# Attention finishing (sum over neighbours, scaling, ELU, residual, statistics) moved one pipeline step later on the vector, scalar and tensor engines

A Trainium2 kernel in raw Bass, reviewed for correctness before it was run.

## The reference

~~~python
import numpy as np
import jax
import jax.numpy as jnp
def _softmax(x, axis=-1):
    return jax.nn.softmax(x, axis=axis)
def _gelu(x):
    return jax.nn.gelu(x, approximate=True)
def _silu(x):
    return jax.nn.silu(x)
def _sigmoid(x):
    return jax.nn.sigmoid(x)
def _layernorm(x, axis=-1, eps=1e-05):
    m = jnp.mean(x, axis=axis, keepdims=True)
    v = jnp.var(x, axis=axis, keepdims=True)
    return (x - m) / jnp.sqrt(v + eps)
def _scatter_add(tgt, idx, src, axis=0):
    return tgt.at[idx].add(src)
def _segment_sum(src, seg, n):
    return jax.ops.segment_sum(src, seg, n)
kernel_name = 'mk_adj_preln_d2_adj_r2_d2f1ac'
def setup_inputs(seed: int=0):
    np.random.seed(seed)
    _w = jnp.asarray
    def _rec_inputs():
        import jax
        import jax.numpy as jnp
        _gk = jax.random.key(seed)
        x = -0.000929 + 1 * jax.random.normal(jax.random.fold_in(_gk, 1), (8192, 128), jnp.float32)
        _a = jax.random.bernoulli(jax.random.fold_in(_gk, 2), 0.000976562, (8192, 8192))
        adj = _a.astype(jnp.int32)
        return (x, adj)
    x, adj = _rec_inputs()
    def _L0_gnn_setup():
        import jax, jax.numpy as jnp
        import numpy as np
        N = 4096
        D_IN = 128
        D_OUT = 128
        ALPHA = 0.2
        NEG = -9000000000000000.0
        key = jax.random.key(seed)
        k1, k2, k3, k4 = jax.random.split(key, 4)
        input = jax.random.normal(k1, (N, D_IN), dtype=jnp.float32)
        adj = jax.random.randint(k2, (N, N), 0, 2, dtype=jnp.int32)
        lim_w = 1.414 * np.sqrt(6.0 / (D_IN + D_OUT))
        W = jax.random.uniform(k3, (D_IN, D_OUT), jnp.float32, -lim_w, lim_w)
        lim_a = 1.414 * np.sqrt(6.0 / (2 * D_OUT + 1))
        a = jax.random.uniform(k4, (2 * D_OUT, 1), jnp.float32, -lim_a, lim_a)
        return {'input': input, 'adj': adj, 'W': W, 'a': a}
    _L0_gnn_all = _L0_gnn_setup()
    _L0_gnn_in = {k: v for k, v in _L0_gnn_all.items() if k in ('W', 'a')}
    del _L0_gnn_all
    def _L1_gnn_setup():
        import jax, jax.numpy as jnp
        import numpy as np
        N = 4096
        IN_F = 128
        OUT_F = 128
        ALPHA = 0.2
        NEG_INF = -9000000000000000.0
        key = jax.random.key(seed)
        k1, k2, k3, k4 = jax.random.split(key, 4)
        h = jax.random.normal(k1, (N, IN_F), dtype=jnp.float32)
        adj = jax.random.randint(k2, (N, N), 0, 2, dtype=jnp.int32)
        W = jax.random.normal(k3, (IN_F, OUT_F), dtype=jnp.float32) * (1.0 / np.sqrt(IN_F))
        limit = 1.414 * np.sqrt(6.0 / (2 * OUT_F + 1))
        a = jax.random.uniform(k4, (2 * OUT_F, 1), dtype=jnp.float32, minval=-limit, maxval=limit)
        return {'h': h, 'adj': adj, 'W': W, 'a': a}
    _L1_gnn_all = _L1_gnn_setup()
    _L1_gnn_in = {k: v for k, v in _L1_gnn_all.items() if k in ('W', 'a')}
    del _L1_gnn_all
    return {'x': x, 'adj': adj, 'L0_gnn_W': _L0_gnn_in['W'], 'L0_gnn_a': _L0_gnn_in['a'], 'L1_gnn_W': _L1_gnn_in['W'], 'L1_gnn_a': _L1_gnn_in['a']}
def reference(x, adj, L0_gnn_W, L0_gnn_a, L1_gnn_W, L1_gnn_a):
    import jax
    import jax.numpy as jnp
    def _L0_gnn_ref(input, adj, W, a):
        import jax, jax.numpy as jnp
        import numpy as np
        N = 4096
        D_IN = 128
        D_OUT = 128
        ALPHA = 0.2
        NEG = -9000000000000000.0
        h = input @ W
        a1 = a[:D_OUT, 0]
        a2 = a[D_OUT:, 0]
        e = (h @ a1)[:, None] + (h @ a2)[None, :]
        e = jnp.where(e > 0, e, ALPHA * e)
        e = jnp.where(adj > 0, e, NEG)
        attention = jax.nn.softmax(e, axis=1)
        h_prime = attention @ h
        return jax.nn.elu(h_prime)
    def _L1_gnn_ref(h, adj, W, a):
        import jax, jax.numpy as jnp
        import numpy as np
        N = 4096
        IN_F = 128
        OUT_F = 128
        ALPHA = 0.2
        NEG_INF = -9000000000000000.0
        Wh = h @ W
        a1 = a[:OUT_F, 0]
        a2 = a[OUT_F:, 0]
        s1 = Wh @ a1
        s2 = Wh @ a2
        e = jax.nn.leaky_relu(s1[:, None] + s2[None, :], negative_slope=ALPHA)
        masked = jnp.where(adj > 0, e, NEG_INF)
        attention = jax.nn.softmax(masked, axis=1)
        h_prime = attention @ Wh
        return jax.nn.elu(h_prime)
    h = jnp.maximum(_layernorm(x, axis=-1), 0.0)
    x = x + _L0_gnn_ref(h, adj, L0_gnn_W, L0_gnn_a)
    h = jnp.maximum(_layernorm(x, axis=-1), 0.0)
    x = x + _L1_gnn_ref(h, adj, L1_gnn_W, L1_gnn_a)
    return x
_drawn_inputs = setup_inputs
def setup_inputs(seed=0):
    import zlib
    import numpy as np
    out = dict(_drawn_inputs(seed))
    spreads = {}
    factors = {}
    for name, (base, spread) in spreads.items():
        noise = np.random.default_rng([zlib.crc32(name.encode()), seed]).standard_normal(out[name].shape)
        drawn = base * np.exp(spread * noise) if base else spread * noise
        out[name] = jnp.asarray(drawn.astype(out[name].dtype))
    for name, factor in factors.items():
        out[name] = (out[name] * factor).astype(out[name].dtype)
    return out
~~~

## The kernel before

This version passed the check below.

Parts that the change does not touch are left out, as marked.

~~~python
from contextlib import ExitStack, contextmanager
import concourse.bass as bass
from concourse import mybir
P = 128
ALPHA = 0.2
NEG = -9000000000000000.0
EPS = 1e-5
ALU = mybir.AluOpType
ACT = mybir.ActivationFunctionType
F32 = mybir.dt.float32
BF16 = mybir.dt.bfloat16
I32 = mybir.dt.int32
U32 = mybir.dt.uint32
AX_X = mybir.AxisListType.X
D = 128
S2, S1 = D, D + 1
AUG = D + 2
ONE = D + 2
ROW = D + 4
CAND = 8
SLOTS = 32
DEG, OWN = SLOTS, SLOTS + 1
OWN_X = SLOTS + 4
OWN_S1 = OWN_X + D
REC = OWN_X + ROW
CW = 2048
BW = 512
BANKS = 2
W4 = 4
GROUPS = 4
LAG = 4
LOW = 256
def weights_stage(nc, const, W_dram, a_dram):
    L = len(W_dram)
    ident, waug = const["ident"], const["waug"]
    with ExitStack() as ctx:
        w_t = ctx.enter_context(nc.sbuf_tensor("w_t", [P, L, D], F32))
        a21 = ctx.enter_context(nc.sbuf_tensor("a21", [P, L, 2], F32))
        ps_t = ctx.enter_context(nc.psum_tensor("ps_wt", [P, L, D], F32))
        ps_a = ctx.enter_context(nc.psum_tensor("ps_wa", [P, L, 2], F32))
# ... lines 41 to 76 left out
def signal(nc, const, name):
    const["signals"].append(nc.alloc_semaphore(name))
# ... lines 79 to 86 left out
def node_transform(nc, const, layer, x_dram, table, self_rows, s2_line, only_if=None):
    N = x_dram.shape[0]
    tag = "" if only_if is None else "again"
    Q = 4
    STEPS = N // (Q * P)
# ... lines 92 to 96 left out
    with ExitStack() as ctx:
        def sb(name, shape):
            return ctx.enter_context(nc.sbuf_tensor(f"{name}{tag}{layer}", shape, F32))
# ... lines 100 to 112 left out
        ps_h = [ctx.enter_context(nc.psum_tensor(f"ps_h{b}_{tag}{layer}", [P, Q, P], F32)) for b in range(2)]
        ps_w = [ctx.enter_context(nc.psum_tensor(f"ps_w{b}_{tag}{layer}", [P, Q, 256], F32)) for b in range(2)]
# ... lines 115 to 119 left out
        ps_l = [ctx.enter_context(nc.psum_tensor(f"ps_l{b}_{tag}{layer}", [P, Q * P], F32)) for b in range(2)]
# ... lines 121 to 223 left out
def dense_attention(nc, const, layer, table, s2_line, adj, x_dram, dst, only_if=None):
    N = x_dram.shape[0]
    NB = N // P
    CW = 2048
    NCH = N // CW
    EW = 512
    NE = N // EW
    KQ = EW // P
    BIG = -2.0 * NEG
# ... lines 233 to 237 left out
    with ExitStack() as ctx:
        def sb(name, shape, dt=F32):
            return ctx.enter_context(nc.sbuf_tensor(f"{name}{layer}", shape, dt))
# ... lines 241 to 258 left out
        ps_t = [ctx.enter_context(nc.psum_tensor(f"d_pst{b}_{layer}", [P, KQ, P], F32)) for b in range(2)]
        ps_o = ctx.enter_context(nc.psum_tensor(f"d_pso_{layer}", [P, ONE + 1], F32))
# ... lines 261 to 278 left out
        C_STEP = 4 * NCH
# ... lines 280 to 294 left out
        def _(dve):
            with when(dve, only_if):
# ... lines 297 to 300 left out
                with dve.Fori(0, NB) as t:
                    dve.wait_ge(e_free, t + 1)
                    for c in range(NCH):
                        ec = e[:, c * CW:(c + 1) * CW]
                        nc.vector.tensor_scalar(ec, s2b[:, c * CW:(c + 1) * CW], wh[:, bass.ds(t, 1), S1], None, ALU.add).then_inc(step, 1)
                        dve.wait_ge(step, C_STEP * t + 4 * c + 1)
                        nc.vector.scalar_tensor_tensor(ec, ec, ALPHA, ec, ALU.mult, ALU.max).then_inc(step, 1)
                        dve.wait_ge(adj_loaded[c], 16 * t + 16)
                        nc.vector.tensor_scalar(pen[:], adj_in[:, c, :], 0, BIG, ALU.is_gt, ALU.mult).then_inc(step, 1)
                        dve.wait_ge(step, C_STEP * t + 4 * c + 3)
                        dve.sem_inc(adj_free, 1)
                        nc.vector.scalar_tensor_tensor(ec, pen[:], NEG, ec, ALU.add, ALU.min).then_inc(step, 1)
                        dve.wait_ge(step, C_STEP * t + 4 * c + 4)
                        op = nc.vector.reduce_max(mx[:, c:c + 1], ec, AX_X)
                        op.then_inc(maxed, 1)
                    dve.wait_ge(maxed, (NCH + 1) * t + NCH)
                    nc.vector.tensor_reduce(neg_max[:], mx[:], AX_X, ALU.max, negate=True).then_inc(maxed, 1)
                    for c in range(NE):
                        dve.wait_ge(turned, NE * t + c + 1)
                        nc.vector.tensor_copy(p_t[:, c % 2], ps_t[c % 2][:]).then_inc(kept, 1)
                    dve.wait_ge(summed, t + 1)
                    nc.vector.reciprocal(rden[:], ps_o[:, ONE:ONE + 1]).then_inc(o_step, 1)
                    dve.wait_ge(o_step, 2 * t + 1)
                    nc.vector.tensor_scalar(o[:], ps_o[:, 0:D], rden[:, 0:1], None, ALU.mult).then_inc(o_step, 1)
                    dve.wait_ge(o_step, 2 * t + 2)
                    nc.vector.tensor_scalar(low[:], o[:], 0.0, None, ALU.min).then_inc(low_ready, 1)
                    dve.wait_ge(x_loaded, 16 * t + 16)
                    nc.vector.scalar_tensor_tensor(res[:], o[:], 0.0, x_in[:], ALU.max, ALU.add).then_inc(x_free, 1)
                    dve.wait_ge(x_free, t + 2)
                    dve.wait_ge(ex_ready, t + 1)
                    dve.wait_ge(stored, 16 * t + 16)
                    nc.vector.scalar_tensor_tensor(fin[:], ex[:], -1.0, res[:], ALU.add, ALU.add).then_inc(fin_ready, 1)
        @block.scalar
        def _(act):
            with when(act, only_if):
                act.sem_inc(e_free, 1)
                with act.Fori(0, NB) as t:
                    act.wait_ge(maxed, (NCH + 1) * t + NCH + 1)
                    for c in range(NE):
                        act.wait_ge(turned, NE * t + c + 1 - 2) if c >= 2 else None
                        nc.scalar.activation(p_row[:, c % 2, :], e[:, c * EW:(c + 1) * EW], ACT.Exp,
                                             bias=neg_max[:, 0:1]).then_inc(exped, 1)
                    act.wait_ge(exped, NE * t + NE)
                    act.sem_inc(e_free, 1)
                    act.wait_ge(low_ready, t + 1)
                    nc.scalar.activation(ex[:], low[:], ACT.Exp).then_inc(ex_ready, 1)
        @block.tensor
        def _(pe):
            with when(pe, only_if):
                pe.wait_ge(resident, 32)
                def product(t, c):
# ... lines 352 to 355 left out
                    if c == NE - 1:
                        op.then_inc(summed, 1)
                with pe.Fori(0, NB) as t:
                    for c in range(NE):
# ... lines 360 to 366 left out
def signals(nc, stage, names):
    return {n: nc.alloc_semaphore(f"{n}_{stage}") for n in names}
# ... lines 369 to 371 left out
def constants_stage(nc, const, N):
    NT = N // P
    GT = NT // GROUPS
# ... lines 375 to 377 left out
    with ExitStack() as ctx:
        col_high = ctx.enter_context(nc.sbuf_tensor("col_high", [1, N], BF16))
# ... lines 380 to 392 left out
        def _(pool):
# ... lines 394 to 398 left out
            nc.gpsimd.affine_select(out=lift[:], in_=lift[:], compare_op=ALU.not_equal, fill=float(N),
                                    base=0, pattern=[[-1, P]], channel_multiplier=1).then_inc(drawn, 1)
            nc.gpsimd.affine_select(out=after[:], in_=ones_bf[:], compare_op=ALU.is_ge, fill=0.0,
                                    base=0, pattern=[[-1, P]], channel_multiplier=1).then_inc(drawn, 1)
            nc.gpsimd.iota(const["falling"][:], [[-1, SLOTS]], base=SLOTS - 1, channel_multiplier=0,
                           allow_small_or_imprecise_dtypes=True).then_inc(drawn, 1)
# ... lines 405 to 415 left out
def pipeline_stage(nc, const, stage, x, adj, table, self_rows, records, out, scan=None, transform=False,
                   order=None, attend=None, lin=None, close=False):
    N = adj.shape[0]
    NT = N // P
    GT = NT // GROUPS
    NCH = N // CW
    BPC = CW // BW
    HPC = BPC // BANKS
    HALVES = N // BW // BANKS
    NBLK = N // BW
    ROUNDS = SLOTS // CAND
    OPS = 2 * ROUNDS + 1
    BIG = -2.0 * NEG
    FAR = float(1 << 20)
    Q = 4
    STEPS = max(c for c in (GT if scan is not None or transform else 0,
# ... lines 432 to 434 left out
    AN = attend[2] if attend else 0
    M0, MSKIP = lin[0:2] if lin else (0, 0)
    MN = lin[2] if lin else 0
# ... lines 438 to 451 left out
                  "relued", "multiplied", "row_ready", "row_free", "stored0", "stored1"]
    if order is not None:
        names += ["own_loaded", "ids_drawn", "o_step", "member_ready", "counted", "ranked", "rec_scattered",
                  "rec_loaded", "counts_ready"]
    if attend:
        names += ["gathered0", "gathered1", "near_ready", "idx_ready", "step", "max_ready", "exp_ready", "p_ready",
                  "parts_ready", "summed", "o_ready", "low_ready", "ex_ready", "fin_ready", "taken_ready", "taken_step"]
    if lin or (attend and layer == 1):
        names += ["out_scattered0", "out_scattered1", "out_free"]
    if lin:
        names += ["l_rooted", "l_inverted", "l_normed", "l_named", "l_turned", "l_relued", "l_multiplied", "l_ready"]
    if transform or close:
        names += ["h_summed", "h_widened", "averaged", "mean_ready"]
# ... lines 465 to 467 left out
    S = lambda n: s[n]
    with ExitStack() as ctx:
        def sb(name, shape, dt=F32):
            return ctx.enter_context(nc.sbuf_tensor(f"{name}_{stage}", shape, dt))
# ... lines 472 to 512 left out
            o = sb("o", [P, D])
            low = sb("low", [P, D])
            ex = sb("ex", [P, D])
            res = sb("res", [P, D])
            fin = sb("fin", [P, 2, D])
            st = sb("st", [P, 6])
        if lin or attend:
            out_idx = sb("out_idx", [P, 2], U32)
        if lin:
            std_all = sb("std_all", [P, MN])
            x_hat1 = sb("x_hat1", [P, 2, D])
            h_t1 = sb("h_t1", [P, D])
        if transform or close:
# ... lines 526 to 530 left out
        FIRST = max(2, LAG if order is not None else 0, ASKIP + 2 if attend else 0, MSKIP + 2 if lin else 0)
        LAST = min([STEPS] + [AN] * (attend is not None) + [MN] * (lin is not None)) - 2
        def steps(engine, body):
# ... lines 534 to 542 left out
            for i in range(hi, STEPS // 2):
                pair(i, 2 * i)
        def attends(at):
            return attend is not None and ASKIP <= at < AN
        def lins(at):
            return lin is not None and MSKIP <= at < MN
        @block.sync
        def _(sp):
            if order is not None:
                sp.dma_start(rec_f[:, :, OWN_X:REC], by_tile(self_rows)[:, order * GT:(order + 1) * GT, :]).then_inc(S("own_loaded"), 16)
            def near_is_there(step, b):
                got = sp.value_load(taken_of[0:1, bass.ds(step + A0, 1)], min_val=16, max_val=16 * SLOTS * NT)
# ... lines 555 to 574 left out
            if attend:
                sp.wait_ge(S("taken_ready"), 1)
            steps(sp, body)
            if scan is not None and attend:
                near_is_there(STEPS - 1, 1)
        @block.gpsimd
        def _(pool):
# ... lines 582 to 593 left out
            def order_records():
# ... lines 595 to 597 left out
                for t in range(GT):
                    pool.indirect_dma_start(records, bass.IndirectOffsetOnAxis(ap=rank_i[:, t:t + 1], axis=0),
                                            rec[:, t, :], None, bounds_check=N - 1, oob_is_err=False).then_inc(S("rec_scattered"), 16)
            def load_records():
                pool.wait_ge(S("counts_ready"), 1)
# ... lines 603 to 605 left out
            def gather(step, i, b):
                here = step - ASKIP
                count = pool.value_load(count_of[0:1, bass.ds(step + A0, 1)], min_val=0, max_val=SLOTS)
                pool.wait_ge(S("idx_ready"), here + 1)
                pool.nop(nofuse=True)
                pool.wait_ge(S("parts_ready"), here + 1)
                pool.nop(nofuse=True)
                def one(k):
                    pool.indirect_dma_start(near[b][:, k, :], None, table[layer], bass.IndirectOffsetOnAxis(ap=idx[b][:, k:k + 1], axis=0),
                                            bounds_check=N - 1, oob_is_err=False).then_inc(S(f"gathered{b}"), 16)
                def slots_from(k):
                    with pool.If(count > k):
# ... lines 618 to 624 left out
            def scatter(step, i, b, skip):
                here = step - skip
                if lin:
                    pool.wait_ge(S("l_named"), here + 1)
                    pool.nop(nofuse=True)
                    pool.wait_ge(S("l_ready"), 2 * here + 2)
                    dst, src = table[1], lin_rows[:, b, :]
                else:
                    pool.wait_ge(S("fin_ready"), 2 * here + 2)
                    dst, src = out, fin[:, b, :]
                pool.nop(nofuse=True)
                pool.indirect_dma_start(dst, bass.IndirectOffsetOnAxis(ap=out_idx[:, b:b + 1], axis=0),
                                        src, None, bounds_check=N - 1, oob_is_err=False).then_inc(S(f"out_scattered{b}"), 16)
            def scattered(step, i, b, skip):
                pool.wait_ge(S(f"out_scattered{b}"), 16 * (i - skip // 2) + 16)
# ... lines 640 to 645 left out
            if order is not None:
                nc.gpsimd.iota(rec[:, :, OWN:OWN + 1], [[P, GT]], base=order * GT * P, channel_multiplier=1).then_inc(S("ids_drawn"), 1)
            if puts:
                pool.sem_inc(S("out_free"), 2)
# ... lines 650 to 675 left out
        def _(dve):
# ... lines 677 to 679 left out
            def listing(n, step, b):
# ... lines 681 to 683 left out
                if n == 0:
                    dve.wait_ge(S("picked"), 2 + HALVES * step)
                    nc.vector.reduce_max(crowded[:, bass.ds(step, 1)], cand[:, b, :, CAND - 1], AX_X).then_inc(S("listed"), 1)
                elif n == OPS - 1:
                    dve.wait_ge(S("listed"), at)
                    nc.vector.tensor_copy(keys[:, bass.ds(step, 1), :].rearrange("p o k -> p (o k)"), top[:]).then_inc(S("listed"), 1)
                else:
# ... lines 691 to 694 left out
                    if m % 2 == 0:
                        nc.vector.max(best, left).then_inc(S("listed"), 1)
                    else:
                        nc.vector.match_replace(rest[:, m // 2 % 2, :], best, left, imm_value=-2.0 * N).then_inc(S("listed"), 1)
            def transforming(n, step, i, b):
                if n in (0, 1):
                    if n == 0:
                        dve.wait_ge(S(f"x_loaded{b}"), 16 * i + 16)
                    for q in (2 * n, 2 * n + 1):
                        nc.vector.bn_stats(stats[:, q, :], x_in[:, b, q, 0:D]).then_inc(S("stat"), 1)
                elif n in (2, 3):
                    dve.wait_ge(S("stat"), Q * step + 2 * (n - 1))
                    dve.nop(nofuse=True)
                    for q in (2 * n - 4, 2 * n - 3):
                        nc.vector.bn_aggr(mv[:, q, :], stats[:, q, :]).then_inc(S("aggr"), 1)
                elif n == 6:
                    dve.wait_ge(S("rooted"), step + 1)
# ... lines 712 to 714 left out
                    dve.wait_ge(S("turned"), step + 1)
                    for q in (2 * n - 14, 2 * n - 13):
                        op = nc.vector.tensor_scalar(x_hat[:, q, :], x_in[:, b, q, 0:D], mv[:, q, 0:1], rstd[:, q:q + 1],
                                                     ALU.subtract, ALU.mult)
                    if n == 8:
                        op.then_inc(S("normed"), 1)
            OWN_STEPS = 10 if layer == 0 else 8
            def attending(n, step, i, b, at):
                here = step - ASKIP
                done = OWN_STEPS * here
                a = step + A0
                deg = all_f[:, bass.ds(a, 1), DEG:DEG + 1].rearrange("p o d -> p (o d)")
                own_s1 = all_f[:, bass.ds(a, 1), OWN_S1:OWN_S1 + 1].rearrange("p o d -> p (o d)")
                own_x = all_f[:, bass.ds(a, 1), OWN_X:OWN_X + D].rearrange("p o d -> p (o d)")
                if n == 0:
                    dve.wait_ge(S("near_ready"), here + 1)
                    nc.vector.tensor_scalar(e[:], near[b][:, :, S2], own_s1, None, ALU.add).then_inc(S("step"), 1)
                    nc.vector.tensor_scalar(pen[:], slot[:], deg, BIG, ALU.is_lt, ALU.mult).then_inc(S("step"), 1)
                elif n == 1:
                    dve.wait_ge(S("step"), done + 1)
                    nc.vector.scalar_tensor_tensor(e[:], e[:], ALPHA, e[:], ALU.mult, ALU.max).then_inc(S("step"), 1)
                elif n == 2:
                    dve.wait_ge(S("step"), done + 3)
                    nc.vector.scalar_tensor_tensor(e[:], pen[:], NEG, e[:], ALU.add, ALU.min).then_inc(S("step"), 1)
                elif n == 3:
                    dve.wait_ge(S("step"), done + 4)
                    nc.vector.tensor_reduce(neg_max[:], e[:], AX_X, ALU.max, negate=True).then_inc(S("max_ready"), 1)
                elif n == 4:
                    nc.vector.tensor_scalar(alone[:], deg, 0.0, None, ALU.is_equal).then_inc(S("step"), 1)
                elif n == 5:
                    dve.wait_ge(S("exp_ready"), here + 1)
                    dve.wait_ge(S("step"), done + 5)
                    nc.vector.scalar_tensor_tensor(p[:], slot[:], deg, p_all[:], ALU.is_lt, ALU.mult, accum_out=den[:]).then_inc(S("p_ready"), 1)
                elif n == 6:
                    dve.wait_ge(S("p_ready"), here + 1)
                    nc.vector.tensor_scalar(den[:], den[:], alone[:, 0:1], None, ALU.add).then_inc(S("step"), 1)
                elif n == 7:
                    dve.wait_ge(S("step"), done + 6)
                    nc.vector.reciprocal(rden[:], den[:]).then_inc(S("step"), 1)
                elif n == 10:
                    if at + 2 < AN:
                        indices(step + 2, b, at)
                elif n == 12:
                    dve.wait_ge(S("summed"), here + 2)
                    dve.wait_ge(S("step"), done + 7)
                    nc.vector.tensor_scalar(o[:], ps_o[:, 0:D], rden[:, 0:1], None, ALU.mult).then_inc(S("o_ready"), 1)
                elif n == 13:
                    dve.wait_ge(S("o_ready"), here + 2)
                    if layer == 1:
                        dve.wait_ge(S("out_free"), here + 1)
                        nc.vector.tensor_copy(out_idx[:, b:b + 1], rec_all[:].bitcast(U32)[:, bass.ds(a, 1), OWN:OWN + 1].rearrange("p o d -> p (o d)")).then_inc(S("fin_ready"), 1)
                    nc.vector.scalar_tensor_tensor(res[:], o[:], 0.0, own_x, ALU.max, ALU.add).then_inc(S("step"), 1)
                elif n == 14:
                    dve.wait_ge(S("ex_ready"), here + 1)
                    dve.wait_ge(S("step"), done + 8)
                    dst = fin[:, b, :] if layer == 1 else own_x
                    nc.vector.scalar_tensor_tensor(dst, ex[:], -1.0, res[:], ALU.add, ALU.add).then_inc(S("fin_ready"), 1)
                elif n == 15 and layer == 0:
                    dve.wait_ge(S("fin_ready"), here + 1)
                    dve.nop(nofuse=True)
                    nc.vector.bn_stats(st[:], own_x).then_inc(S("step"), 1)
                elif n == 16 and layer == 0:
                    dve.wait_ge(S("step"), done + 9)
                    dve.nop(nofuse=True)
                    nc.vector.bn_aggr(mv_all[:, bass.ds(a, 1), :].rearrange("p o d -> p (o d)"), st[:]).then_inc(S("step"), 1)
            def indices(step, b, at):
                if order is not None and at is not None and at + 2 == LAG:
                    dve.wait_ge(S("rec_loaded"), 16)
                nc.vector.tensor_copy(idx[b][:], rec_all[:].bitcast(U32)[:, bass.ds(step + A0, 1), 0:SLOTS].rearrange("p o k -> p (o k)")).then_inc(S("idx_ready"), 1)
            def normalizing(n, step, b):
                here = step - MSKIP
                m = step + M0
                if n == 8:
                    dve.wait_ge(S("l_turned"), here + 1)
                    dve.wait_ge(S("out_free"), here + 1)
                    own_x = all_f[:, bass.ds(m, 1), OWN_X:OWN_X + D].rearrange("p o d -> p (o d)")
                    mean = mv_all[:, bass.ds(m, 1), 0:1].rearrange("p o d -> p (o d)")
                    nc.vector.tensor_copy(out_idx[:, b:b + 1], rec_all[:].bitcast(U32)[:, bass.ds(m, 1), OWN:OWN + 1].rearrange("p o d -> p (o d)")).then_inc(S("l_named"), 1)
                    nc.vector.tensor_scalar(x_hat1[:, b, :], own_x, mean, rstd_all[:, bass.ds(m, 1)], ALU.subtract, ALU.mult).then_inc(S("l_normed"), 1)
            def order_rows():
                chain = [0]
# ... lines 796 to 814 left out
                link(nc.vector.reduce_sum(rank[:], upto_own[:].rearrange("p (c t) -> p t c", t=GT), AX_X))
                nc.vector.tensor_scalar(rank_i[:], rank[:], float(order * GT * P), None, ALU.add).then_inc(S("ranked"), 1)
                link(nc.vector.tensor_tensor(above[:], upto[0:1, :].rearrange("p (c t) -> p t c", t=GT)[:, GT - 1:GT, 0:SLOTS - 1].to_broadcast([1, GT, SLOTS - 1]),
                                             const["first_row"][:].unsqueeze(2).to_broadcast([1, GT, SLOTS - 1]), ALU.is_gt))
# ... lines 819 to 827 left out
            def take():
# ... lines 829 to 833 left out
                for b in range(2):
                    nc.vector.tensor_tensor_scan(taken_sum[0:1, b:n:2], const["one"][0:1, :].to_broadcast([1, n // 2]),
                                                 taken[0:1, b:n:2], 0.0, ALU.mult, ALU.add).then_inc(ts, 1)
                dve.wait_ge(ts, 3)
                nc.vector.tensor_copy(taken_of[0:1, lo:hi], taken_sum[0:1, 0:n]).then_inc(S("taken_ready"), 1)
            if transform:
                nc.vector.memset(rows[:], 1.0).then_inc(S("padded"), 1)
# ... lines 841 to 852 left out
            def body(step, i, b, at):
                for n in range(17):
                    if scan is not None and n < NBLK:
                        if n % BANKS == 0:
                            h = n // BANKS
                            dve.wait_ge(S("keyed"), HALVES * step + h + 1)
                            dve.nop(nofuse=True)
                        op = nc.vector.max(cand[:, b, n, :], ps_keys[h % 2][:, n % BANKS, :])
                        if n % BANKS == BANKS - 1:
                            op.then_inc(S("picked"), 1)
                    if scan is not None and n < OPS:
                        listing(n, step, 1 - b)
                    if transform:
                        transforming(n, step, i, b)
                    if attends(at):
                        attending(n, step, i, b, at)
                    elif n == 10 and attend and ASKIP <= at + 2 < AN:
                        indices(step + 2, b, at)
                    if lins(at):
                        normalizing(n, step, b)
            steps(dve, body)
            if scan is not None:
                for n in range(OPS):
                    listing(n, STEPS, 1)
            if transform or close:
                dve.wait_ge(S("relued" if transform else "l_relued"), GT if transform else MN - MSKIP + 1)
                width = GT if transform else NT
                nc.vector.reduce_sum(h_sum[:], h_sums[:, 0:width], AX_X).then_inc(S("h_summed"), 1)
                dve.wait_ge(S("h_summed"), 1)
                nc.vector.tensor_copy(h_sum_wide[:], h_sum[:].to_broadcast([P, P])).then_inc(S("h_widened"), 1)
                dve.wait_ge(S("averaged"), 1)
                nc.vector.tensor_scalar(mean_wh[:], ps_o[:, 0:D], 1.0 / N, None, ALU.mult).then_inc(S("mean_ready"), 1)
            if close:
                nc.vector.reduce_max(flag[:], const["over"][:], AX_X).then_inc(S("flagged"), 1)
# ... lines 887 to 889 left out
        def _(act):
            if lin:
                nc.scalar.activation(std_all[:, MSKIP:MN], mv_all[:, M0 + MSKIP:M0 + MN, 1], ACT.Sqrt, bias=eps[:, 0:1]).then_inc(S("l_rooted"), 1)
            if scan is not None:
                act.sem_inc(S("edge_ready"), NCH)
# ... lines 895 to 899 left out
                    sign(0, c)
            if attend:
                act.wait_ge(S("taken_ready"), 1)
                if order is not None:
                    act.wait_ge(S("counts_ready"), 1)
                act.sem_inc(S("parts_ready"), 2)
            def body(step, i, b, at):
                def next_sign(c):
                    if scan is not None and at + 1 < GT:
                        act.wait_ge(S("keyed"), HALVES * step + HPC * (c + 1))
                        sign(step + 1, c)
                here = step - ASKIP
                there = step - MSKIP
                a, m = step + A0, step + M0
                if attends(at):
                    act.wait_ge(S("max_ready"), here + 1)
                    nc.scalar.activation(p_all[:], e[:], ACT.Exp, bias=neg_max[:, 0:1]).then_inc(S("exp_ready"), 1)
                if transform:
                    act.wait_ge(S("aggr"), Q * step + Q)
                    nc.scalar.activation(std[:], mv[:, :, 1], ACT.Sqrt, bias=eps[:, 0:1]).then_inc(S("rooted"), 1)
                next_sign(0)
                if attends(at):
                    count = act.value_load(count_of[0:1, bass.ds(a, 1)], min_val=0, max_val=SLOTS)
                    act.wait_ge(S("p_ready"), here + 1)
                    act.wait_ge(S("summed"), here + 1)
                    def weigh(k):
                        for j in range(k, k + W4):
                            nc.scalar.activation(parts[:, j, :], near[b][:, j, 0:D], ACT.Copy, scale=p[:, j:j + 1])
                        if k + W4 < SLOTS:
                            with act.If(count > k + W4):
                                weigh(k + W4)
                    weigh(0)
                    nc.scalar.activation(base[:], mean_wh[:], ACT.Copy, scale=alone[:, 0:1]).then_inc(S("parts_ready"), 1)
                next_sign(1)
                if attends(at):
                    act.wait_ge(S("o_ready"), here + 2)
                    nc.scalar.activation(low[:], o[:], ACT.Relu, scale=-1.0).then_inc(S("low_ready"), 1)
                    act.wait_ge(S("low_ready"), here + 1)
                    nc.scalar.activation(ex[:], low[:], ACT.Exp, scale=-1.0).then_inc(S("ex_ready"), 1)
                if NCH > 2:
                    next_sign(2)
                if lins(at):
                    act.wait_ge(S("l_turned"), there + 3)
                    act.wait_ge(S("l_multiplied"), there + 1)
                    nc.scalar.activation(h_t1[:], ps_lin[:, 0, 0:D], ACT.Relu, accum_out=h_sums[:, bass.ds(m, 1)]).then_inc(S("l_relued"), 1)
                if transform:
                    act.wait_ge(S("turned"), step + 2)
                    nc.scalar.activation(h_t[:], ps_h[:].rearrange("p (q n) -> p q n", q=Q), ACT.Relu, accum_out=h_sums[:, bass.ds(step, 1)]).then_inc(S("relued"), 1)
                if NCH > 3:
                    next_sign(3)
# ... lines 950 to 956 left out
                    wide = ps_lin[:].rearrange("p a (h w) -> p (a h) w", w=256)
                    act.wait_ge(S("multiplied"), step + 1)
                    act.wait_ge(S("row_free"), step + 1)
                    nc.scalar.activation(rows[:, b, :, 0:AUG], wide[:, :, 0:AUG], ACT.Copy).then_inc(S("row_ready"), 1)
                    nc.scalar.activation(x_in[:, b, :, D:D + 1], wide[:, :, S1:S1 + 1], ACT.Copy).then_inc(S("row_ready"), 1)
            steps(act, body)
        @block.tensor
        def _(pe):
            if order is not None:
                flat = member[:].rearrange("p c t -> p (c t)")
                pe.wait_ge(S("member_ready"), 1)
                nc.tensor.matmul(ps_lin[:, 0, :SLOTS * GT], const["after"][:], flat, start=True, stop=True)
                nc.tensor.matmul(ps_lin[:, 1, :SLOTS * GT], const["ones_bf"][:], flat, start=True, stop=True).then_inc(S("counted"), 1)
            if attend:
                pe.wait_ge(S("taken_ready"), 1)
                if order is not None:
                    pe.wait_ge(S("counts_ready"), 1)
                pe.sem_inc(S("summed"), 1)
                pe.sem_inc(S("o_ready"), 1)
            if transform:
                pe.sem_inc(S("turned"), 1)
            if lin:
                pe.sem_inc(S("l_turned"), 2)
                pe.sem_inc(S("l_multiplied"), 1)
                pe.sem_inc(S("l_relued"), 1)
            def body(step, i, b, at):
                here = step - ASKIP
                there = step - MSKIP
                if attends(at):
                    count = pe.value_load(count_of[0:1, bass.ds(step + A0, 1)], min_val=0, max_val=SLOTS)
                for h in range(HALVES):
                    c = h // HPC
                    if scan is not None:
                        pe.wait_ge(S("picked"), HALVES * step + h + 1)
                        for w in range(BANKS):
                            k = h * BANKS + w
# ... lines 993 to 1000 left out
                        op.then_inc(S("keyed"), 1)
                    if transform and h == 5 * HALVES // 8:
                        pe.wait_ge(S("normed"), step + 1)
                        for q in range(Q):
                            op = nc.tensor.transpose(ps_h[:, q * P:(q + 1) * P], x_hat[:, q, :], ident[:])
                        op.then_inc(S("turned"), 1)
                    if attends(at) and h == 5 * HALVES // 8:
                        pe.wait_ge(S("parts_ready"), here + 3)
                        pe.wait_ge(S("o_ready"), here + 1)
                        def add(k):
                            for j in range(k, k + W4):
                                nc.tensor.matmul(ps_o[:, 0:D], ident[:], parts[:, j, :], start=j == 0, stop=False)
                            if k + W4 < SLOTS:
                                with pe.If(count > k + W4):
                                    add(k + W4)
                        add(0)
                        nc.tensor.matmul(ps_o[:, 0:D], ident[:], base[:], start=False, stop=True).then_inc(S("summed"), 1)
                    if lins(at) and h == 6 * HALVES // 8:
                        pe.wait_ge(S("l_normed"), there + 1)
                        pe.wait_ge(S("l_relued"), there + 1)
                        nc.tensor.transpose(ps_lin[:, 0, 0:D], x_hat1[:, b, :], ident[:]).then_inc(S("l_turned"), 1)
                if transform:
                    pe.wait_ge(S("relued"), step + 1)
                    wide = ps_lin[:].rearrange("p a (h w) -> p (a h) w", w=256)
                    for q in range(Q):
                        op = nc.tensor.matmul(wide[:, q, 0:AUG], h_t[:, q, :], waug[:, 0, :], start=True, stop=True)
                    op.then_inc(S("multiplied"), 1)
                if lins(at):
                    pe.wait_ge(S("l_relued"), there + 2)
                    nc.tensor.matmul(ps_lin[:, 1, 0:AUG], h_t1[:], waug[:, 1, :], start=True, stop=True).then_inc(S("l_multiplied"), 1)
            steps(pe, body)
            if transform or close:
                pe.wait_ge(S("h_widened"), 1)
                nc.tensor.matmul(ps_o[:, 0:D], h_sum_wide[:], waug[:, 0 if transform else 1, 0:D], start=True, stop=True).then_inc(S("averaged"), 1)
            if close:
                pe.wait_ge(S("flagged"), 1)
                nc.tensor.matmul(ps_h[0:1, 0:1], flag[:], const["one"][:], start=True, stop=True).then_inc(S("flags_summed"), 1)
    finish(nc, s)
def gat_kernel(nc, x, adj, W0, a0, W1, a1, out):
    N = x.shape[0]
    NT = N // P
    GT = NT // GROUPS
    table = [nc.dram_tensor(f"table{l}", [N, ROW], F32, kind="Internal").ap() for l in range(2)]
    s2_line = [nc.dram_tensor(f"s2_line{l}", [1, N], F32, kind="Internal").ap() for l in range(2)]
    self_rows = nc.dram_tensor("self_rows", [N, ROW], F32, kind="Internal").ap()
    x_mid = nc.dram_tensor("x_mid", [N, D], F32, kind="Internal").ap()
    records = nc.dram_tensor("records", [N, REC], I32, kind="Internal").ap()
    with ExitStack() as ctx:
        def sb(name, shape, dt=F32):
            return ctx.enter_context(nc.sbuf_tensor(name, shape, dt))
# ... lines 1051 to 1060 left out
        with ExitStack() as fast:
            def fb(name, shape, dt=F32):
                const[name] = fast.enter_context(nc.sbuf_tensor(name, shape, dt))
            def bank(name, shape):
                return fast.enter_context(nc.psum_tensor(name, shape, F32))
# ... lines 1066 to 1087 left out
            const["near"] = [fast.enter_context(nc.sbuf_tensor(f"near{b}", [P, SLOTS, ROW], F32)) for b in range(2)]
# ... lines 1089 to 1092 left out
            constants_stage(nc, const, N)
            def stage(name, **parts):
                pipeline_stage(nc, const, name, x, adj, table, self_rows, records, out, **parts)
            stage("s0", scan=0, transform=True)
# ... lines 1097 to 1113 left out
_INS = ["x", "adj", "L0_gnn_W", "L0_gnn_a", "L1_gnn_W", "L1_gnn_a"]
def kernel(**inputs):
# ... lines 1116 to 1121 left out
    for name in _INS:
        a = _np.ascontiguousarray(inputs[name])
        arrays[f"in_{name}"] = a
        args.append(nc.dram_tensor(f"in_{name}", a.shape, _mybir.dt.from_np(a.dtype), kind="ExternalInput").ap())
    out = nc.dram_tensor("out", inputs["x"].shape, _mybir.dt.float32, kind="ExternalOutput").ap()
# ... lines 1127 to 1130 left out
~~~

## The change

Within a step, the tensor engine's neighbour sum and the ELU tail depended on a long chain through gather, softmax and weighting. The change software-pipelines that chain: step t computes scores, softmax weights and weighted rows for tile t, while the sum, the division, the ELU and the statistics of tile t-1 run in the same step. The sum is split into two halves that fit between the first scan blocks. The tail gets its own `fin_step` counter, a staging tile `mv1`, and an epilogue for the last tile of each stage.

~~~diff
--- before.py
+++ after.py
@@ -454,9 +454,9 @@
         names += ["own_loaded", "ids_drawn", "o_step", "member_ready", "counted", "ranked", "rec_scattered",
                   "rec_loaded", "counts_ready"]
     if attend:
         names += ["gathered0", "gathered1", "near_ready", "idx_ready", "step", "max_ready", "exp_ready", "p_ready",
-                  "parts_ready", "summed", "o_ready", "low_ready", "ex_ready", "fin_ready", "taken_ready", "taken_step"]
+                  "parts_ready", "summed", "o_ready", "low_ready", "ex_ready", "fin_ready", "fin_step", "taken_ready", "taken_step"]
     if lin or (attend and layer == 1):
         names += ["out_scattered0", "out_scattered1", "out_free"]
     if lin:
         names += ["l_rooted", "l_inverted", "l_normed", "l_named", "l_turned", "l_relued", "l_multiplied", "l_ready"]
@@ -515,8 +515,9 @@
             ex = sb("ex", [P, D])
             res = sb("res", [P, D])
             fin = sb("fin", [P, 2, D])
             st = sb("st", [P, 6])
+            mv1 = sb("mv1", [P, 2])
         if lin or attend:
             out_idx = sb("out_idx", [P, 2], U32)
         if lin:
             std_all = sb("std_all", [P, MN])
@@ -717,9 +718,10 @@
                         op = nc.vector.tensor_scalar(x_hat[:, q, :], x_in[:, b, q, 0:D], mv[:, q, 0:1], rstd[:, q:q + 1],
                                                      ALU.subtract, ALU.mult)
                     if n == 8:
                         op.then_inc(S("normed"), 1)
-            OWN_STEPS = 10 if layer == 0 else 8
+            OWN_STEPS = 7
+            FIN_STEPS = 4 if layer == 0 else 1
             def attending(n, step, i, b, at):
                 here = step - ASKIP
                 done = OWN_STEPS * here
                 a = step + A0
@@ -753,31 +755,38 @@
                     nc.vector.reciprocal(rden[:], den[:]).then_inc(S("step"), 1)
                 elif n == 10:
                     if at + 2 < AN:
                         indices(step + 2, b, at)
-                elif n == 12:
+            def finishing(n, step, b):
+                here = step - ASKIP
+                done = FIN_STEPS * here
+                a = step + A0
+                own_x = all_f[:, bass.ds(a, 1), OWN_X:OWN_X + D].rearrange("p o d -> p (o d)")
+                if n == 4:
                     dve.wait_ge(S("summed"), here + 2)
-                    dve.wait_ge(S("step"), done + 7)
                     nc.vector.tensor_scalar(o[:], ps_o[:, 0:D], rden[:, 0:1], None, ALU.mult).then_inc(S("o_ready"), 1)
-                elif n == 13:
+                elif n == 5:
                     dve.wait_ge(S("o_ready"), here + 2)
                     if layer == 1:
                         dve.wait_ge(S("out_free"), here + 1)
                         nc.vector.tensor_copy(out_idx[:, b:b + 1], rec_all[:].bitcast(U32)[:, bass.ds(a, 1), OWN:OWN + 1].rearrange("p o d -> p (o d)")).then_inc(S("fin_ready"), 1)
-                    nc.vector.scalar_tensor_tensor(res[:], o[:], 0.0, own_x, ALU.max, ALU.add).then_inc(S("step"), 1)
-                elif n == 14:
+                    nc.vector.scalar_tensor_tensor(res[:], o[:], 0.0, own_x, ALU.max, ALU.add).then_inc(S("fin_step"), 1)
+                elif n == 8:
                     dve.wait_ge(S("ex_ready"), here + 1)
-                    dve.wait_ge(S("step"), done + 8)
+                    dve.wait_ge(S("fin_step"), done + 1)
                     dst = fin[:, b, :] if layer == 1 else own_x
                     nc.vector.scalar_tensor_tensor(dst, ex[:], -1.0, res[:], ALU.add, ALU.add).then_inc(S("fin_ready"), 1)
-                elif n == 15 and layer == 0:
+                elif n == 9 and layer == 0:
                     dve.wait_ge(S("fin_ready"), here + 1)
                     dve.nop(nofuse=True)
-                    nc.vector.bn_stats(st[:], own_x).then_inc(S("step"), 1)
-                elif n == 16 and layer == 0:
-                    dve.wait_ge(S("step"), done + 9)
+                    nc.vector.bn_stats(st[:], own_x).then_inc(S("fin_step"), 1)
+                elif n == 10 and layer == 0:
+                    dve.wait_ge(S("fin_step"), done + 2)
                     dve.nop(nofuse=True)
-                    nc.vector.bn_aggr(mv_all[:, bass.ds(a, 1), :].rearrange("p o d -> p (o d)"), st[:]).then_inc(S("step"), 1)
+                    nc.vector.bn_aggr(mv1[:], st[:]).then_inc(S("fin_step"), 1)
+                elif n == 11 and layer == 0:
+                    dve.wait_ge(S("fin_step"), done + 3)
+                    nc.vector.tensor_copy(mv_all[:, bass.ds(a, 1), :].rearrange("p o d -> p (o d)"), mv1[:]).then_inc(S("fin_step"), 1)
             def indices(step, b, at):
                 if order is not None and at is not None and at + 2 == LAG:
                     dve.wait_ge(S("rec_loaded"), 16)
                 nc.vector.tensor_copy(idx[b][:], rec_all[:].bitcast(U32)[:, bass.ds(step + A0, 1), 0:SLOTS].rearrange("p o k -> p (o k)")).then_inc(S("idx_ready"), 1)
@@ -863,15 +872,20 @@
                     if scan is not None and n < OPS:
                         listing(n, step, 1 - b)
                     if transform:
                         transforming(n, step, i, b)
+                    if attends(at - 1):
+                        finishing(n, step - 1, 1 - b)
                     if attends(at):
                         attending(n, step, i, b, at)
                     elif n == 10 and attend and ASKIP <= at + 2 < AN:
                         indices(step + 2, b, at)
                     if lins(at):
                         normalizing(n, step, b)
             steps(dve, body)
+            if attends(STEPS - 1):
+                for n in range(4, 12):
+                    finishing(n, STEPS - 1, 1)
             if scan is not None:
                 for n in range(OPS):
                     listing(n, STEPS, 1)
             if transform or close:
@@ -902,8 +916,13 @@
                 act.wait_ge(S("taken_ready"), 1)
                 if order is not None:
                     act.wait_ge(S("counts_ready"), 1)
                 act.sem_inc(S("parts_ready"), 2)
+            def grow(here):
+                act.wait_ge(S("o_ready"), here + 2)
+                nc.scalar.activation(low[:], o[:], ACT.Relu, scale=-1.0).then_inc(S("low_ready"), 1)
+                act.wait_ge(S("low_ready"), here + 1)
+                nc.scalar.activation(ex[:], low[:], ACT.Exp, scale=-1.0).then_inc(S("ex_ready"), 1)
             def body(step, i, b, at):
                 def next_sign(c):
                     if scan is not None and at + 1 < GT:
                         act.wait_ge(S("keyed"), HALVES * step + HPC * (c + 1))
@@ -917,8 +936,10 @@
                 if transform:
                     act.wait_ge(S("aggr"), Q * step + Q)
                     nc.scalar.activation(std[:], mv[:, :, 1], ACT.Sqrt, bias=eps[:, 0:1]).then_inc(S("rooted"), 1)
                 next_sign(0)
+                if attends(at - 1):
+                    grow(here - 1)
                 if attends(at):
                     count = act.value_load(count_of[0:1, bass.ds(a, 1)], min_val=0, max_val=SLOTS)
                     act.wait_ge(S("p_ready"), here + 1)
                     act.wait_ge(S("summed"), here + 1)
@@ -930,13 +951,8 @@
                                 weigh(k + W4)
                     weigh(0)
                     nc.scalar.activation(base[:], mean_wh[:], ACT.Copy, scale=alone[:, 0:1]).then_inc(S("parts_ready"), 1)
                 next_sign(1)
-                if attends(at):
-                    act.wait_ge(S("o_ready"), here + 2)
-                    nc.scalar.activation(low[:], o[:], ACT.Relu, scale=-1.0).then_inc(S("low_ready"), 1)
-                    act.wait_ge(S("low_ready"), here + 1)
-                    nc.scalar.activation(ex[:], low[:], ACT.Exp, scale=-1.0).then_inc(S("ex_ready"), 1)
                 if NCH > 2:
                     next_sign(2)
                 if lins(at):
                     act.wait_ge(S("l_turned"), there + 3)
@@ -959,8 +975,10 @@
                     act.wait_ge(S("row_free"), step + 1)
                     nc.scalar.activation(rows[:, b, :, 0:AUG], wide[:, :, 0:AUG], ACT.Copy).then_inc(S("row_ready"), 1)
                     nc.scalar.activation(x_in[:, b, :, D:D + 1], wide[:, :, S1:S1 + 1], ACT.Copy).then_inc(S("row_ready"), 1)
             steps(act, body)
+            if attends(STEPS - 1):
+                grow(STEPS - 1 - ASKIP)
         @block.tensor
         def _(pe):
             if order is not None:
                 flat = member[:].rearrange("p c t -> p (c t)")
@@ -978,13 +996,30 @@
             if lin:
                 pe.sem_inc(S("l_turned"), 2)
                 pe.sem_inc(S("l_multiplied"), 1)
                 pe.sem_inc(S("l_relued"), 1)
+            def count_at(step):
+                return pe.value_load(count_of[0:1, bass.ds(step + A0, 1)], min_val=0, max_val=SLOTS)
+            def add(half, count, here):
+                def groups(k, end):
+                    for j in range(k, k + W4):
+                        nc.tensor.matmul(ps_o[:, 0:D], ident[:], parts[:, j, :], start=j == 0, stop=False)
+                    if k + W4 < end:
+                        with pe.If(count > k + W4):
+                            groups(k + W4, end)
+                if half == 0:
+                    pe.wait_ge(S("parts_ready"), here + 3)
+                    pe.wait_ge(S("o_ready"), here + 1)
+                    groups(0, 2 * W4)
+                else:
+                    with pe.If(count > 2 * W4):
+                        groups(2 * W4, SLOTS)
+                    nc.tensor.matmul(ps_o[:, 0:D], ident[:], base[:], start=False, stop=True).then_inc(S("summed"), 1)
             def body(step, i, b, at):
                 here = step - ASKIP
                 there = step - MSKIP
-                if attends(at):
-                    count = pe.value_load(count_of[0:1, bass.ds(step + A0, 1)], min_val=0, max_val=SLOTS)
+                if attends(at - 1):
+                    count = count_at(step - 1)
                 for h in range(HALVES):
                     c = h // HPC
                     if scan is not None:
                         pe.wait_ge(S("picked"), HALVES * step + h + 1)
@@ -1003,19 +1038,10 @@
                         pe.wait_ge(S("normed"), step + 1)
                         for q in range(Q):
                             op = nc.tensor.transpose(ps_h[:, q * P:(q + 1) * P], x_hat[:, q, :], ident[:])
                         op.then_inc(S("turned"), 1)
-                    if attends(at) and h == 5 * HALVES // 8:
-                        pe.wait_ge(S("parts_ready"), here + 3)
-                        pe.wait_ge(S("o_ready"), here + 1)
-                        def add(k):
-                            for j in range(k, k + W4):
-                                nc.tensor.matmul(ps_o[:, 0:D], ident[:], parts[:, j, :], start=j == 0, stop=False)
-                            if k + W4 < SLOTS:
-                                with pe.If(count > k + W4):
-                                    add(k + W4)
-                        add(0)
-                        nc.tensor.matmul(ps_o[:, 0:D], ident[:], base[:], start=False, stop=True).then_inc(S("summed"), 1)
+                    if attends(at - 1) and h < 2:
+                        add(h, count, here - 1)
                     if lins(at) and h == 6 * HALVES // 8:
                         pe.wait_ge(S("l_normed"), there + 1)
                         pe.wait_ge(S("l_relued"), there + 1)
                         nc.tensor.transpose(ps_lin[:, 0, 0:D], x_hat1[:, b, :], ident[:]).then_inc(S("l_turned"), 1)
@@ -1028,8 +1054,12 @@
                 if lins(at):
                     pe.wait_ge(S("l_relued"), there + 2)
                     nc.tensor.matmul(ps_lin[:, 1, 0:AUG], h_t1[:], waug[:, 1, :], start=True, stop=True).then_inc(S("l_multiplied"), 1)
             steps(pe, body)
+            if attends(STEPS - 1):
+                count = count_at(STEPS - 1)
+                for half in range(2):
+                    add(half, count, STEPS - 1 - ASKIP)
             if transform or close:
                 pe.wait_ge(S("h_widened"), 1)
                 nc.tensor.matmul(ps_o[:, 0:D], h_sum_wide[:], waug[:, 0 if transform else 1, 0:D], start=True, stop=True).then_inc(S("averaged"), 1)
             if close:
~~~

## The check

The check is the build for the chip, then a run in the instruction-level simulator with its race detector on. The run must end, and the outputs must be finite and agree with the reference within bounds. The ways it can end:

A. it passes
B. a data race: two accesses to the same memory (SBUF, PSUM or DRAM) that nothing orders, a PSUM bank conflict among them
C. a semaphore race: a wait that different increments can meet, or an increment or clear that is not ordered with a wait and can change what the wait sees
D. deadlock or hang: instructions wait on each other for ever, whether the build finds the cycle, the simulator stops, or the run times out
E. NaN or inf turns up in an output or on the way
F. wrong values: finite, but they differ from the reference by more than the check allows
G. a read of memory that was never written or still holds another tile's data, or an access out of bounds
H. the build refuses the kernel: no space, an operand or instruction that the hardware rules do not allow, or a check of the builder such as low-precision accumulation
I. the chip stops the program with an error

## The review, before the run

**Counts.** `step` now gets 2+1+1+1+1+1 = 7 increments per tile (n = 0, 1, 2, 4, 6, 7), matching `OWN_STEPS = 7`. `fin_step` gets 4 in layer 0 (n = 5, 9, 10, 11) and 1 in layer 1, matching `FIN_STEPS`. The waits `done + 1`, `+ 2`, `+ 3` name the right increments. `summed` and `o_ready` start at 1 and `parts_ready` at 2, so `here + 2` and `here + 3` mean "this tile's".

**Reuse across the shift.**
- `alone` and `p` for tile t are rewritten at n = 4 and 5. `finishing(4)` of t-1 runs first and waits `summed`, which follows ACT's reads of both. Safe.
- `parts` and `base`: ACT waits `summed >= here + 1`, so the sum of t-1 is over. Safe.
- `ps_o`: `add(0)` waits `o_ready`, so the product of t-2 has been read. Scan matmuls between the halves write `ps_keys`; `ps_o` is taken to have its own bank.
- `o`, `low`, `ex`, `res`: ordered through `o_ready`, `low_ready`, `ex_ready` and `fin_step`. Safe.
- `st`, `mv1`: ordered by `fin_step`. Safe.
- `fin`, `out_idx`: the parity `1 - b` is right, and the epilogue uses 1 for the odd last step. `out_free` still guards them.

**Cycles inside a scan step.** PE at h = 1 needs `picked >= 8t+2`. With the apparent two initial credits, that asks only for earlier steps' blocks. DVE at n = 4 needs `keyed` for h = 2 and `summed`, both after PE's two halves. ACT reaches `grow` after exp and `next_sign(0)`, which needs `keyed >= 8t+2`. No cycle there.

**GpSimd order.** Layer 1's `scatter` waits `fin_ready >= 2*here+2`, which now comes in DVE's next step, after `near_ready` of the next tile. If the unseen pool body scatters tile t before it gathers t+1, the kernel hangs. Prefetching `idx` two steps ahead suggests that scatter lags, but the body is not shown.

**`rden`: least trust.** The old product waited `dve.wait_ge(S("step"), done + 7)`, which is the reciprocal's increment. The new `n == 4` waits only `summed`. The `summed` chain is PE ← `parts_ready` ← ACT ← `p_ready`, and that ends at n = 5. It covers neither n = 6 nor the reciprocal at n = 7.

In the steady state the next tile's n = 1 wait closes this. `step >= 7*(here+1)+1` cannot pass before the seventh increment of the previous tile.

The epilogue `for n in range(4, 12): finishing(n, STEPS - 1, 1)` has no next tile:
- With scan, PE's last `picked` waits reach DVE work issued after n = 7, so `summed` carries the order.
- In layer 0, n = 9 of the last step waits `fin_ready` from the n = 8 operation, issued after the reciprocal. Covered.
- In layer 1 there should be no scan, transform or lin, so `STEPS = AN`. With T the last tile, the final DVE sequence is:
  1. n = 7: reciprocal, `step` becomes 7T+7.
  2. n = 8: wait `ex_ready >= T` and `fin_step >= T`, write `fin` of T-1. Layer 1 has no n = 9 wait.
  3. Epilogue n = 4: wait `summed >= T+2`, then read `rden[:, 0:1]`.

No wait after the reciprocal depends on its completion. This is a same-engine read after write through a [P,1] scalar with no semaphore. The Trainium skill's page on VectorE performance modes says that program order and the pipeline drain do not make such a read safe. One operation does lie between, so values would probably be right. The race detector should still object, and the rest of this code puts a wait on each such dependency.

**Other.** Nested `If` groups match `weigh`'s thresholds (4, 8, …, 28). `mv1` adds 8 bytes per partition. Arithmetic is unchanged, so wrong values are unlikely.

Chances: A 0.25, B 0.52, C 0.03, D 0.13, E 0.01, F 0.02, G 0.02, H 0.02, I 0.00.

Forecast: B

## The result

The version failed with a data race.

~~~text
RaceCondition: Single-core race (core 0)
READ(rden_layer1) without proper synchronization with prior op WRITE(rden_layer1) which is DVE instruction #4014, but this READ is only synchronized with DVE instructions through #4013.
Prior Instruction I-24955 : DVE Reciprocal wait:S[step_layer1]>=447 out=[dt.float32@rden_layer1_set:[[1, 128], [1, 1]]] in=[dt.float32@den_layer1_set:[[1, 128], [1, 1]]]  update:S[step_layer1]++1
Current Instruction I-24960 : DVE TensorScalarPtr wait:S[summed_layer1]>=65 out=[dt.float32@o_layer1_set:[[128, 128], [1, 128]]] in=[dt.float32@ps_o_set:[[512, 128], [1, 128]], dt.float32@rden_layer1_set:[[1, 128], [1, 1]]] op0=AluOpType.mult reverse0=False op1=AluOpType.bypass reverse1=False apply_transpose=False is_tensor_scalar_addr=False is_scalar_tensor_tensor=False is_tensor_tensor_scan=False negate_second_output=False  update:S[o_ready_layer1]++1
~~~

## The repair

A later version passed the same check. Against the failing version:

~~~diff
--- before.py
+++ after.py
@@ -757,18 +757,19 @@
                     if at + 2 < AN:
                         indices(step + 2, b, at)
             def finishing(n, step, b):
                 here = step - ASKIP
                 done = FIN_STEPS * here
                 a = step + A0
                 own_x = all_f[:, bass.ds(a, 1), OWN_X:OWN_X + D].rearrange("p o d -> p (o d)")
                 if n == 4:
                     dve.wait_ge(S("summed"), here + 2)
+                    dve.wait_ge(S("step"), OWN_STEPS * (here + 1))
                     nc.vector.tensor_scalar(o[:], ps_o[:, 0:D], rden[:, 0:1], None, ALU.mult).then_inc(S("o_ready"), 1)
                 elif n == 5:
                     dve.wait_ge(S("o_ready"), here + 2)
                     if layer == 1:
                         dve.wait_ge(S("out_free"), here + 1)
                         nc.vector.tensor_copy(out_idx[:, b:b + 1], rec_all[:].bitcast(U32)[:, bass.ds(a, 1), OWN:OWN + 1].rearrange("p o d -> p (o d)")).then_inc(S("fin_ready"), 1)
                     nc.vector.scalar_tensor_tensor(res[:], o[:], 0.0, own_x, ALU.max, ALU.add).then_inc(S("fin_step"), 1)
                 elif n == 8:
                     dve.wait_ge(S("ex_ready"), here + 1)
~~~

## Why

**The fault.** The old product of tile `here` was preceded by two waits: `summed`, and `dve.wait_ge(S("step"), done + 7)`. The second named the increment of `nc.vector.reciprocal(rden[:], den[:])`. The change moved the product into `finishing`, split the counter into `step` and `fin_step`, and dropped that wait. What remained before the read of `rden[:, 0:1]` is `dve.wait_ge(S("summed"), here + 2)`.

`summed` does not carry the reciprocal. The tensor engine raises it after `parts_ready`. The scalar engine raises `parts_ready` after `p_ready`. `p_ready` comes from n = 5, and the reciprocal is n = 7.

**The message, counted out.**
- The reciprocal waits `done + 6`. With `OWN_STEPS = 7`, 447 = 7·63 + 6, so `here` = 63.
- The read waits `summed` >= 65 = 63 + 2, so it is the product of the same tile.
- 8192 / 128 = 64 tiles, so 63 is the last one. Its product is the epilogue's: `for n in range(4, 12): finishing(n, STEPS - 1, 1)`.

Between the two instructions the vector engine has only n = 8 of tile 62. Its `ex_ready` wait leads back to that tile's product at n = 4. Its `fin_step` >= 63 wait leads to n = 5. Both lie before the reciprocal. The latest vector completion that any wait ahead of the read on this engine leads back to is n = 6, through the reciprocal's own wait on 447. That fits "only synchronized with DVE instructions through #4013" against a write numbered #4014, if those numbers skip separate waits.

**Why earlier tiles are clean.** In the loop, `finishing` at n = 4 of the next step runs after that step's n = 2, which waits `step` >= 7·(here+1) + 3. Seven increments from the old tile and three from the new are all that exist by then, so the wait needs every one, the reciprocal's included.

**Why layer 0 was not reported.** Its last step also runs n = 9, which waits for `fin_ready` from n = 8, an operation issued after the reciprocal. The message names only `rden_layer1`, which is consistent with this.

**The repair.** One line was added: `dve.wait_ge(S("step"), OWN_STEPS * (here + 1))`. For tile 63 it waits for 448, which only the reciprocal's increment can complete. The read then follows the completed write. This cures the missing order and does not merely hide it. In the loop the value has already been reached when the line runs, so it can neither block nor create a cycle. The later version passed the same check.

`mv1`, the two halves of `add`, `grow`, `fin_step` and the shifted parities are the same in the later version that passed and are not part of the fault.

**Not settled.** Whether the failing version's output would have been right was not run to an answer. The values of `STEPS`, `AN` and `ASKIP` for this stage are not printed; the counts only fit a stage of 64 tiles.

## On a chip

The Trainium skill's VectorE performance modes page reports that a [P,1] statistic used as the very next operation's scalar, with no semaphore, was read stale in every trial on trn2, and that one intervening vector operation removed the effect. Here the n = 8 operation lies between the reciprocal and the read, so the value would probably be right, but no wait guarantees it; a stale read would scale the last tile by an older `rden`. No chip run is shown.

## The review in hindsight

The review was right in letter, buffer and place. The deciding step was to follow `summed` back to its source ("that ends at n = 5") and then ask which tile has no successor: "The epilogue ... has no next tile". It listed the final sequence down to "wait `summed >= T+2`, then read `rden[:, 0:1]`", which is the reported pair with T = 63.

The argument for the steady state leaves one premise unsaid. It says that the n = 1 wait, `step >= 7*(here+1)+1`, "cannot pass before the seventh increment of the previous tile". By count alone, six increments of the old tile and the two of n = 0 also give 7·here + 8, so the claim rests on the vector engine's increments arriving in issue order. The code's own n = 1 wait and the layer 0 argument under Why rest on the same order. The wait that needs every increment by count is the next one, at n = 2, for 7·(here+1) + 3. The conclusion stands either way, because n = 2 also precedes the product at n = 4.

The 0.13 on a hang rested on gpsimd lines left out above; the later version, which changes only the one wait, passed.

## What to carry to other kernels

When work is moved one pipeline step later and its counter is split, list every wait the old place had and name, for each, what carries that order in the new place. An order that holds in the loop only because the next trip happens to wait must be checked again in the epilogue, where there is no next trip. Program order on the vector engine does not replace a wait for a [P,1] scalar that an earlier instruction wrote.
